# A change to a kernel

A Trainium2 kernel in raw Bass. Each change is traced through the code before it is run; then its result is given, and at the end why.

## The inputs

From the reference program:

~~~python
kernel_name = 'mk_seq_preln_d1_jaxref_r4_13ca23'
~~~

The reference program's inputs, by name, type and shape:

~~~text
L0_attn_x: float32 [8, 512, 256]
L0_attn_wq: float32 [256, 256]
L0_attn_wk: float32 [256, 256]
L0_attn_wv: float32 [256, 256]
L0_attn_wo: float32 [256, 256]
L0_attn_wg1: float32 [256, 128]
L0_attn_wg2: float32 [128, 256]
L0_attn_norm_w: float32 [256]
L0_ffn_centroids: float32 [8, 256]
L0_ffn_ln_g: float32 [8, 256]
L0_ffn_ln_b: float32 [8, 256]
L0_ffn_w1: float32 [8, 1024, 256]
L0_ffn_b1: float32 [8, 1024]
L0_ffn_w2: float32 [8, 256, 1024]
L0_ffn_b2: float32 [8, 256]
~~~

## The kernel

This version passes the check below. Parts that the changes do not touch are left out, as marked.

~~~python
from contextlib import ExitStack
from collections import namedtuple
import numpy as np
import concourse.bass as bass
from concourse import mybir
ALU = mybir.AluOpType
ACT = mybir.ActivationFunctionType
F32 = mybir.dt.float32
BF16 = mybir.dt.bfloat16
F32R = mybir.dt.float32r
I32 = mybir.dt.int32
U8 = mybir.dt.uint8
AX_X = mybir.AxisListType.X
P = 128
EPS = 1e-5
Step = namedtuple("Step", "half par of")
def before(s, n):
    v = s.par - n
    return Step(s.half + v // s.of, v % s.of, s.of)
def number(s):
    return s.half * s.of + s.par
def need(eng, sem, per, s, k):
    base = per * s.par + k + 1
    if not isinstance(s.half, int):
        eng.wait_ge(sem, s.half * (s.of * per) + base)
    elif s.of * per * s.half + base > 1:
        eng.wait_ge(sem, s.of * per * s.half + base)
# ... lines 28 to 30 left out
def build_program(nc, x, wq, wk, wv, wo, wg1, wg2, norm_w, centroids_t, ln_g, ln_b, w1_t, b1, w2_t, b2, out):
    NSEQ, T, D = x.shape
    G1 = wg1.shape[1]
    E = b2.shape[0]
    F = w1_t.shape[1] // (E * (D // P))
    TJ = T // P
    DC = D // P
    H = D // P
    NCH = H * TJ
    FC = F // P
# ... lines 41 to 44 left out
    LEVELS = 7
    MASKED = 5
    HALF = P // 2
# ... lines 48 to 51 left out
    EARLY = NSEQ - 3
    SLOTS = 4
    NA = 3 * SLOTS
    PAIRS = NCH // 2
# ... lines 56 to 60 left out
    with ctx:
        def sb(name, shape, dt):
            return ctx.enter_context(nc.sbuf_tensor(name, shape, dt))
        def sem(name):
            return ctx.enter_context(nc.semaphore(name))
# ... lines 66 to 71 left out
        class Layout:
            def __init__(self, at, end):
                self.at, self.end = at, end
            def take(self, n):
                self.at += n
                assert self.at <= self.end, (self.at, self.end)
                return arena[:, self.at - n:self.at]
# ... lines 79 to 118 left out
        wo_sb = lay.take(DC * D)
        lay2 = Layout(lay.at, ARENA - TJ * RW)
        row_sb = Layout(ARENA - TJ * RW, ARENA).take(TJ * RW)
        mask_f = x1[:, 0:LEVELS * 2 * HALF]
# ... lines 123 to 128 stand in the diff
        lay3.at = dead_at - F
        h_low = lay3.take_rounded("h_low", F)
# ... lines 131 to 152 left out
        b2_sb = arena[:, h_at + F:h_at + F + E * D]
        assert h_at + F + E * D <= dead_at - F
        ident = sb("ident", [P, P], F32)
        ones = sb("ones", [P, P], F32)
# ... lines 157 to 164 stand in the diff
        b_col = sb("b_col", [P, E * DC], F32)
        b1_col = sb("b1_col", [P, E * FC], F32)
# ... lines 167 to 183 left out
        bank_a = [ctx.enter_context(nc.psum_tensor(f"bank_a{i}", [P, 512], F32)) for i in range(2)]
        bank_l = [ctx.enter_context(nc.psum_tensor(f"bank_l{i}", [P, 512], F32)) for i in range(2)]
        bank_b = [ctx.enter_context(nc.psum_tensor(f"bank_b{i}", [P, 512], F32)) for i in range(2)]
# ... lines 187 to 189 left out
        s_row_out = [sem(f"rows_stored{i}") for i in range(2)]
# ... lines 191 to 200 left out
        s_small = sem("small_loaded")
        s_w1 = [sem(f"w1_loaded{i}") for i in range(SLOTS)]
        s_w2 = sem("w2_loaded")
        s_b2 = sem("b2_loaded")
# ... lines 205 to 217 left out
        s_xn = sem("xn_ready")
# ... lines 219 to 235 left out
        s_at0 = sem("attn_diag_set")
# ... lines 237 to 239 left out
        s_pick = sem("level_picked")
        s_wide = sem("wide_levels_picked")
# ... lines 242 to 244 left out
        s_state = sem("state_ready")
        s_o = sem("o_done")
        s_og = sem("o_gated")
# ... lines 248 to 266 left out
        s_idx = sem("indices_ready")
        s_put = sem("put_ready")
        s_rows = [sem(f"rows_gathered{i}") for i in range(SLOTS)]
        s_zt = sem("z_transposed")
        s_xl = sem("xl_ready")
        s_h = sem("h_done")
        s_hb = sem("h_biased")
        s_hr = sem("h_ready")
        s_whi = sem("w2_high_ready")
        s_wlo = sem("w2_low_ready")
        s_hlo = sem("h_low_ready")
# ... lines 278 to 280 left out
        s_out = [sem(f"rows_out{i}") for i in range(SLOTS)]
        s_mask = sem("mask_made")
# ... lines 283 to 295 left out
        def keys(buf, h=None):
            n = PAIRS if h is None else PAIRS // H
            return strided(buf, 0 if h is None else h * n * PAIR, [PAIR, n], [K_ODD - K_EVEN, 2], [1, P])
        def queries(buf):
            return strided(buf, Q_EVEN, [PAIR, PAIRS], [1, 2 * P])
# ... lines 301 to 306 stand in the diff
            return strided(buf, m * PAIR + Q_EVEN + h, [Q_ODD - Q_EVEN - h, 2], [2 * h, P // (2 * h)], [1, h])
        def updated(buf, h, l, second):
# ... lines 309 to 328 left out
        def need_apart(eng, sem, per, s, k):
            need(eng, sem, per, s, k)
            eng.sem_inc(s_held, 1)
# ... lines 332 to 339 left out
        def expert_of(t):
            if isinstance(t.half, int):
                return tile_expert[0:1, number(t):number(t) + 1]
            return tile_expert[0:1, bass.ds(number(t), 1)]
# ... lines 344 to 351 left out
        LAST_BUT_ONE, LAST_SEQ = Step(NSEQ // 2 - 1, 0, 2), Step(NSEQ // 2 - 1, 1, 2)
        def tile(n):
            return Step(n // SLOTS, n % SLOTS, SLOTS)
        def rounds(eng, turn):
            with eng.Fori(NA // SLOTS, LAST - 1) as r:
                for i in range(SLOTS):
                    turn(Step(r, i, SLOTS))
            for i in range((LAST - 1) * SLOTS, TILES):
                turn(Step(i // SLOTS, i % SLOTS, SLOTS))
        def in_parts(t):
# ... lines 362 to 367 stand in the diff
        def _(sp):
            sp.dma_start(tiles(x_sb[0]), x_t[0]).then_inc(s_x[0], 16)
            sp.dma_start(wk_sb.rearrange("p (c n) -> p c n", c=DC), wk.rearrange("(c p) n -> p c n", p=P)).then_inc(s_wk, 16)
            sp.dma_start(wq_sb.rearrange("p (c n) -> p c n", c=DC), wq.rearrange("(c p) n -> p c n", p=P)).then_inc(s_wq, 16)
            sp.dma_start(tiles(x_sb[1]), x_t[1]).then_inc(s_x[1], 16)
            sp.dma_start(wo_sb.rearrange("p (c n) -> p c n", c=DC), wo.rearrange("(c p) n -> p c n", p=P)).then_inc(s_wo_in, 16)
            sp.dma_start(norm_col[:, :], norm_w).then_inc(s_wo_in, 16)
            sp.dma_start(cent_sb[:, :], centroids_t).then_inc(s_small, 16)
            sp.dma_start(g_col[:, :], ln_g).then_inc(s_small, 16)
            sp.dma_start(b_col[:, :], ln_b).then_inc(s_small, 16)
            sp.dma_start(b1_col[:, :], b1).then_inc(s_small, 16)
            for e in range(E):
                w = slice(e * FC * D, (e + 1) * FC * D)
                sp.dma_start(w2_sb[:, w], w2_t[:, w]).then_inc(s_w2, 16)
            def step(a, b, c, nxt):
                ahead = before(nxt, -1) if nxt is not None else None
                if ahead is not None and number(ahead) < NSEQ:
                    need_apart(sp, s_xn, TJ, a, TJ)
                    sp.dma_start(tiles(x_sb[ahead.par]), seq_rows(x_t, ahead)).then_inc(s_x[ahead.par], 16)
                if a is None:
                    need(sp, s_o, 2, c, 2)
                    need(sp, s_og, 2, c, 2)
# ... lines 390 to 397 stand in the diff
                    need_apart(sp, s_zn, TJ, b, 0)
                    need_apart(sp, s_base, TJ, b, 0)
                    need_apart(sp, s_t2, DC, b, 0)
                    need_apart(sp, s_mom["u"], TJ, b, 0)
                    sp.dma_start(tiles(x_res), seq_rows(x_t, b)).then_inc(s_xres, 16)
            def fetch_w1(t):
                p = t.par
                if isinstance(t.half, int):
                    sp.wait_ge(s_idx, 1 if number(t) < NA else 3)
                e = sp.value_load(expert_of(t), min_val=0, max_val=E - 1)
# ... lines 408 to 416 stand in the diff
            start_at_one(pool, [*s_ve.values(), *s_neg.values(), *s_rstd.values(), *s_shift.values(), s_sloti, s_tree, s_qk, s_q0, s_bscale])
            made = 0
# ... lines 419 to 442 left out
            def make_masks():
                pool.memset(mask_f, 1.0).then_inc(s_setup, 1)
                for side in range(2):
                    pool.wait_ge(s_setup, made + 1 + side * 2 * LEVELS)
# ... lines 447 to 456 left out
                pool.wait_ge(s_setup, made + 1 + 4 * LEVELS)
                pool.sem_inc(s_mask, 1)
            def norm(n, s):
                need_apart(pool, s_mom[n], TJ, s, TJ)
                pool.tensor_scalar(neg_mean[n][:, :], mom[n][:, :, 0], -1.0, None, ALU.mult).then_inc(s_neg[n], 1)
                pool.tensor_scalar(var_eps[n][:, :], mom[n][:, :, 1], EPS, None, ALU.add).then_inc(s_ve[n], 1)
                need(pool, s_ve[n], 1, s, 1)
                pool.tensor_tensor(rstd[n][:, :], var_eps[n][:, :], minus_half[:, 0:TJ], ALU.pow).then_inc(s_rstd[n], 1)
                need(pool, s_rstd[n], 1, s, 1)
                need(pool, s_neg[n], 1, s, 1)
                pool.tensor_tensor(shift[n][:, :], neg_mean[n][:, :], rstd[n][:, :], ALU.mult).then_inc(s_shift[n], 1)
            def double_norm(s):
                need_apart(pool, s_mom["u"], TJ, s, TJ)
                pool.tensor_scalar(neg_mean["u"][:, :], mom["u"][:, :, 0], -1.0, None, ALU.mult).then_inc(s_neg["u"], 1)
                pool.tensor_scalar(var_eps["u"][:, 0:TJ], mom["u"][:, :, 1], EPS, None, ALU.add).then_inc(s_ve["u"], 1)
                pool.tensor_scalar(var_eps["u"][:, TJ:2 * TJ], mom["u"][:, :, 1], 1.0 + EPS, EPS * EPS, ALU.mult,
                                   ALU.add).then_inc(s_ve["u"], 1)
# ... lines 474 to 477 left out
                pool.tensor_tensor(shift["u"][:, :].rearrange("p (two j) -> p two j", two=2),
                                   neg_mean["u"][:, :].unsqueeze(1).broadcast_to([P, 2, TJ]),
                                   rstd["u"][:, :].rearrange("p (two j) -> p two j", two=2), ALU.mult).then_inc(s_shift["u"], 1)
                pool.tensor_scalar(base_scale[:, :], rstd["u"][:, 0:TJ], 1.0, None, ALU.add).then_inc(s_bscale, 1)
            def scatter_rows(c):
# ... lines 483 to 487 left out
                need_apart(pool, s_base, TJ, c, TJ)
                need_apart(pool, s_alpha, 1, c, 1)
                for j in range(TJ):
                    t = n * TJ + j
# ... lines 492 to 509 stand in the diff
                    need(pool, s_state, 5, before(a, 2), 5)
                    for l in range(1, LEVELS + 1):
                        if l > 1:
                            need(pool, s_tree, LEVELS, a, l - 1)
                        two = tree(dec, l - 1).rearrange("p (n two) -> p n two", two=2)
                        pool.tensor_tensor(tree(dec, l), two[:, :, 0], two[:, :, 1], ALU.mult).then_inc(s_tree, 1)
# ... lines 516 to 518 left out
                    pool.tensor_tensor(split_chunks(qk), split_chunks(q_raw), keys(kq[a.par]), ALU.mult).then_inc(s_qk, 1)
# ... lines 520 to 522 left out
                    need(pool, s_aff, 1, c, 0)
                    double_norm(c)
# ... lines 525 to 531 stand in the diff
                    need(pool, s_o, 2, before(a, 2), 2)
                    pool.tensor_tensor(queries(kq[a.par]), q_raw.rearrange("p (m s) -> p m s", s=2 * P),
                                       tree(dec, 0).rearrange("p (m s) -> p m s", s=2 * P), ALU.mult).then_inc(s_q0, 1)
            def gather(n):
                p = n % SLOTS
                need(pool, s_yo, 1, Step(n // SLOTS - 1, p, SLOTS), 1)
                pool.indirect_dma_start(out=gathered[p].bitcast(I32), out_offset=None, in_=rows,
                                        in_offset=bass.IndirectOffsetOnAxis(ap=take_idx[:, n:n + 1], axis=0)).then_inc(s_rows[p], 16)
            def target(n):
                p = n % SLOTS
                pool.wait_ge(s_rows[p], 16 * (n // SLOTS) + 16)
                pool.tensor_scalar(put_of[:, n:n + 1], gathered[p][:, 2 * D + 1:2 * D + 2], skip[:, n:n + 1], None, ALU.add).then_inc(s_put, 1)
# ... lines 544 to 549 left out
            def turn(n):
                target(n)
                if n + SLOTS < TILES:
                    pool.wait_ge(s_put, n + 1)
                    gather(n + SLOTS)
                scatter(n)
            norm("x", Step(0, 0, 2))
# ... lines 557 to 567 stand in the diff
            for n in range(NA - SLOTS, TILES):
                turn(n)
            for p in range(SLOTS):
                pool.wait_ge(s_out[p], 16 * ((TILES - p + SLOTS - 1) // SLOTS))
        @block.scalar
        def _(act):
# ... lines 574 to 579 left out
            def mix(b, l, h):
# ... lines 581 to 583 left out
                for odd in range(2):
                    if l > 0:
                        need(act, s_up, 2 * H * LEVELS, b, 2 * (H * (l - 1) + h) + odd + 1)
                    copy(mixed_to(k_mix[l % 2], h, l, odd), mixed_from(kq[b.par], h, l, odd)).then_inc(s_mix, 1)
            def wide_pick(b, l):
                h = 2 ** l
                need(act, s_lev, H * LEVELS, b, H * l + H)
                if l == MASKED:
                    need(act, s_at0, H, b, H)
# ... lines 593 to 599 stand in the diff
                               scale=rstd[n][:, j:j + 1]).then_inc(done, 1)
            def x_norm(a):
# ... lines 602 to 606 left out
            def xn_copy(a, i):
# ... lines 608 to 610 left out
                copy(xn_high[:, i * T:(i + 1) * T], bank_a[i][:, :]).then_inc(s_xnt, 1)
            def k_sigmoid(a, h):
# ... lines 613 to 615 left out
                act.activation(keys(kq[a.par], h), split_chunks(bank_a[h][:, :]), ACT.Sigmoid).then_inc(s_k, 1)
# ... lines 617 to 622 left out
            def q_sigmoid(a, h):
# ... lines 624 to 627 left out
                act.activation(q_raw[:, h * T:(h + 1) * T], bank_a[h][:, :], ACT.Sigmoid).then_inc(s_qs, 1)
# ... lines 629 to 637 left out
            def k_tok_copies(b):
                need(act, s_k7, 1, b, 1)
                need(act, s_kv, 2, b, 0)
                copy(k_tok[:, 0:512], bank_b[0][:, :]).then_inc(s_kt, 1)
                copy(k_tok[:, 512:768], bank_b[1][:, 0:256]).then_inc(s_kt, 1)
# ... lines 643 to 647 left out
            def v_copy(a, j):
# ... lines 649 to 651 left out
                copy(tiles(v_sb[a.par])[:, j], bank_a[j % 2][:, 0:D]).then_inc(s_v, 1)
            def gate_sigmoid(a, j):
# ... lines 654 to 656 left out
                act.activation(tiles(gate[a.par])[:, j], bank_a[j % 2][:, D:2 * D], ACT.Sigmoid).then_inc(s_gate, 1)
# ... lines 658 to 662 left out
            def rows_of(c, js=range(TJ)):
# ... lines 664 to 666 left out
                if n > 0:
                    act.wait_ge(s_row_out[n > EARLY], 16 * TJ * (n - EARLY if n > EARLY else n))
# ... lines 669 to 674 left out
            def step(a, b, c, nxt):
                def of(s, f, *args):
                    if s is not None:
                        f(s, *args)
# ... lines 679 to 694 left out
                of(a, q_sigmoid, 0)
                of(c, o_copy, 0)
# ... lines 697 to 702 stand in the diff
                of(b, wide_pick, 5)
                of(a, q_sigmoid, 1)
# ... lines 705 to 707 left out
                    of(a, v_copy, j)
                    of(a, gate_sigmoid, j)
# ... lines 710 to 715 stand in the diff
                of(c, rows_of, range(2))
                of(nxt, xn_copy, 0)
# ... lines 718 to 720 left out
            def gains(t):
                if isinstance(t.half, int):
                    act.wait_ge(s_idx, 1 if number(t) < NA else 3)
                e = act.value_load(expert_of(t), min_val=0, max_val=E - 1)
# ... lines 725 to 731 stand in the diff
                for i in range(2):
                    need(act, s_hb, 2, t, i + 1)
                    w = slice(i * F // 2, (i + 1) * F // 2)
                    act.activation((h_high if in_parts(t) else h_act)[:, w], h_sb[:, w], ACT.Relu).then_inc(s_hr, 1)
            def high_part(t):
# ... lines 737 to 741 left out
                copy(w2_high[t.par % 2], w2_of(e)).then_inc(s_whi, 1)
            def turn(t):
                relu(t)
                if exists(before(t, -1)) and in_parts(before(t, -1)):
                    high_part(before(t, -1))
                if exists(before(t, -2)):
                    gains(before(t, -2))
# ... lines 749 to 754 left out
            copy(wg1_t, bank_b[1][:, 0:DC * P]).then_inc(s_w1tc, 1)
            for i in range(DC):
                xn_copy(Step(0, 0, 2), i)
            act.wait_ge(s_wv, 16)
            copy(vg_half(wvg_high, 0), wv_sb).then_inc(s_whigh, 1)
# ... lines 760 to 784 stand in the diff
        def _(pe):
            start_at_one(pe, [s_tp, s_kz, s_qz, s_vg, s_dz, s_lev, s_k7, s_kv, s_o, s_ot, s_y, s_t2, s_affz, s_rank, s_zt, s_h, s_ye])
            def level(b, l, h):
                buf = kq[b.par]
# ... lines 789 to 798 stand in the diff
                need(pe, s_xn, TJ, a, TJ)
                need(pe, s_at0, H, a, 0)
# ... lines 801 to 833 left out
            def diagonal(a, h):
                need(pe, s_qk, 1, a, 1)
                need(pe, s_v, TJ, a, h + 3)
                need(pe, s_gate, TJ, a, h + 3)
# ... lines 838 to 844 stand in the diff
                        m = pe.transpose(bank_b[n // 4][:, n % 4 * P:(n % 4 + 1) * P],
                                         chunk(kq[b.par], h, c, KEY), ident[:, :])
# ... lines 847 to 859 left out
            def outputs(b, half, between=None):
# ... lines 861 to 863 left out
                for c in (2 * half, 2 * half + 1):
                    for h in range(H):
# ... lines 866 to 872 left out
                        if (c % 2, h) == (1, H - 1):
                            m.then_inc(s_o, 1)
# ... lines 875 to 877 left out
            def o_transposes(c, i):
                if i == 0:
                    need(pe, s_aff, 1, c, 0)
                else:
                    need(pe, s_x1t, DC, c, 0)
                    need(pe, s_slot, 2, c, 0)
                for j in range(TJ):
                    need(pe, s_on, TJ, c, TJ if i else j + 1)
                    m = pe.transpose(bank_c[i][:, j * P:(j + 1) * P], tiles(o_sb)[:, j, i * P:(i + 1) * P], ident[:, :])
                m.then_inc(s_ot, 1)
# ... lines 888 to 909 left out
            def ranks(c):
                need(pe, s_route, 6, c, 6)
                need(pe, s_x1t, DC, c, DC)
                if number(c) in (EARLY - 1, NSEQ - 1):
                    pe.matmul(bank_c[1][:, E * TJ:E * (TJ + 1)], ones[:, :], upto5[:, :, TJ], start=True, stop=True).then_inc(s_total, 1)
                pe.matmul(bank_c[1][:, 0:E * TJ], earlier, hot5[:, :, 1:TJ + 1], start=True, stop=False)
                pe.matmul(bank_c[1][:, 0:E * TJ], ones[:, :], upto5[:, :, 0:TJ], start=False, stop=True).then_inc(s_rank, 1)
            def step(a, b, c, nxt):
                def of(s, f, *args):
                    if s is not None:
                        f(s, *args)
                if b is not None and isinstance(b.half, int) and number(b) == 0:
                    pe.wait_ge(s_wo, DC)
                    pe.wait_ge(s_small, 64)
# ... lines 924 to 942 left out
                of(a, q_proj, 0, 1)
# ... lines 944 to 949 stand in the diff
                of(c, out_proj, 0, 0)
# ... lines 951 to 954 left out
                of(b, level, 6, 0)
# ... lines 956 to 967 stand in the diff
                    x1_transposes(c)
# ... lines 969 to 979 left out
                of(nxt, transposes, 1)
            def z_transposes(t):
                p = t.par
# ... lines 983 to 994 stand in the diff
                        m = pe.matmul(bank_a[k // 4][:, k % 4 * P:(k % 4 + 1) * P], w1_now[t.par][:, i * F + k * P:i * F + (k + 1) * P],
                                      xl_t[t.par % 2][:, i * P:(i + 1) * P], start=(i == 0), stop=(i == DC - 1))
                    if k % 4 == 3:
                        m.then_inc(s_h, 1)
            def down(t):
                p = t.par % 2
                if isinstance(t.half, int):
                    pe.wait_ge(s_idx, 1 if number(t) < NA else 3)
                e = pe.value_load(expert_of(t), min_val=0, max_val=E - 1)
                need(pe, s_yb, 1, before(t, 2), 1)
                for k in range(FC):
                    if k % 4 == 0:
                        need(pe, s_hr, 2, t, k // 4 + 1)
                    m = pe.matmul(bank_l[p][:, 0:D], h_act[:, k * P:(k + 1) * P], w2_sb[:, bass.ds(e * (FC * D) + k * D, D)],
                                  start=(k == 0), stop=(k == FC - 1))
                m.then_inc(s_ye, 1)
# ... lines 1011 to 1027 left out
            def turn(t):
                if exists(before(t, -1)):
                    up(before(t, -1))
                if exists(before(t, -2)):
                    z_transposes(before(t, -2))
                if in_parts(t):
                    down_in_parts(t)
                else:
                    down(t)
# ... lines 1037 to 1044 left out
            for i in range(DC):
                m = pe.matmul(bank_b[0][:, i * D:(i + 1) * D], wg1_t[:, i * P:(i + 1) * P], wg2_sb, start=True, stop=True)
            m.then_inc(s_w12, 1)
            pe.wait_ge(s_whigh, 2)
# ... lines 1049 to 1077 stand in the diff
        def _(dve):
            start_at_one(dve, [*s_stat.values(), *s_mom.values(), s_xlo, s_f0, s_q, s_up, s_pick, s_state, s_og,
                               s_x1, s_at0, s_aff, s_best, s_route, s_slot, s_hb, s_yb, s_yo])
# ... lines 1081 to 1091 left out
            def x_stats(a):
                dve.wait_ge(s_x[a.par], a.half * 16 + 16)
                need(dve, s_mom["x"], TJ, a, 0)
                stats("x", x_sb[a.par], a)
            def xn_low_part(a, i):
# ... lines 1097 to 1099 left out
                dve.tensor_tensor(xn_low[:, x], bank_a[i][:, :], xn_high[:, x], ALU.subtract).then_inc(s_xlo, 1)
            def update(b, l, h):
                need(dve, s_lev, H * LEVELS, b, H * l + h + 1)
                if l > 0:
                    need(dve, s_tree, LEVELS, b, l)
                    need(dve, s_up, 2 * H * LEVELS, b, 2 * (H * (l - 1) + h + 1))
                for second in range(2):
# ... lines 1107 to 1120 stand in the diff
                need(dve, s_dz, H, a, h + 1)
                dve.tensor_tensor(attn_t[a.par][:, h * T:(h + 1) * T].rearrange("p (n t) -> p n t", t=P),
                                  bank_a[h][:, :].rearrange("p (n t) -> p n t", t=P),
                                  ident[:, :].unsqueeze(1).broadcast_to([P, TJ, P]), ALU.mult).then_inc(s_at0, 1)
            def affinities(c):
                need(dve, s_rstd["u"], 1, c, 1)
                need(dve, s_affz, 1, c, 1)
                dve.tensor_tensor(by_e(aff[:, :]), by_e(bank_c[0][:, 0:TJ * E]),
                                  rstd["u"][:, 0:TJ].unsqueeze(2).broadcast_to([P, TJ, E]), ALU.mult).then_inc(s_aff, 1)
# ... lines 1130 to 1132 left out
            def route(c):
# ... lines 1134 to 1140 left out
                dve.scalar_tensor_tensor(out=by_e(is_max), in0=by_e(is_max), scalar=-float(E), in1=over_j(iota_e[:, :]),
                                         op0=ALU.mult, op1=ALU.add).then_inc(s_route, 1)
# ... lines 1143 to 1148 left out
                dve.scalar_tensor_tensor(out=hot5[:, :, 1:TJ + 1].rearrange("p e j -> p j e"), in0=over_j(iota_e[:, :]),
                                         scalar=-float(E), in1=over_e(first), op0=ALU.add, op1=ALU.is_equal).then_inc(s_route, 1)
                need(dve, s_route, 6, c, 5)
                dve.tensor_tensor_scan(out=upto, data0=carry, data1=hot, initial=0.0, op0=ALU.mult, op1=ALU.add).then_inc(s_route, 1)
# ... lines 1153 to 1171 left out
            def tile_experts(t0, n):
# ... lines 1173 to 1177 left out
                dve.tensor_copy(tile_expert[:, t0:t0 + n], picked_e).then_inc(s_idx, 1)
# ... lines 1179 to 1188 left out
            def early_tables():
# ... lines 1190 to 1192 left out
                dve.tensor_scalar(take_idx[:, 0:NA], column_of(4, NA), row_at[:, 1:2], None, ALU.add).then_inc(s_idx, 1)
# ... lines 1194 to 1197 left out
            def last_tables(part):
# ... lines 1199 to 1206 left out
                else:
# ... lines 1208 to 1212 left out
                    dve.tensor_tensor(take_idx[:, NA:TS], row, last_row, ALU.min).then_inc(s_idx, 1)
# ... lines 1214 to 1216 left out
                    dve.tensor_scalar(skip[:, NA:TS], row, float(SKIP), None, ALU.mult).then_inc(s_idx, 1)
            def slots(c):
# ... lines 1219 to 1226 left out
                dve.tensor_reduce(slot_f[:, n * TJ:(n + 1) * TJ], by_e(place), AX_X, ALU.add).then_inc(s_slot, 1)
            def centre():
                dve.wait_ge(s_csum, 1)
                cent = cent_sb[:, :].rearrange("p (c e) -> p c e", e=E)
                dve.scalar_tensor_tensor(out=cent, in0=bank_c[0][:, 0:E].unsqueeze(1).broadcast_to([P, DC, E]), scalar=-1.0 / D,
                                         in1=cent, op0=ALU.mult, op1=ALU.add).then_inc(s_cent, 1)
# ... lines 1233 to 1241 left out
            def residual(c, half):
                need(dve, s_y, 2, c, half + 1)
                if half == 0:
                    dve.wait_ge(s_xres, number(c) * 16 + 16)
# ... lines 1246 to 1249 left out
                dve.tensor_tensor(x1[:, w], bank_c[half][:, :], x_res[:, w], ALU.add).then_inc(s_x1, 1)
            def states(b):
                need(dve, s_kv, 2, b, 1)
                f7 = tree(decay[b.par], LEVELS)
                dve.tensor_copy(state[:, 0:D], bank_b[0][:, 0:D]).then_inc(s_state, 1)
                for c in range(1, TJ - 1):
                    for h in range(H):
# ... lines 1257 to 1261 left out
                        dve.scalar_tensor_tensor(out=state[:, n * P:(n + 1) * P], in0=state[:, (n - H) * P:(n - H + 1) * P],
                                                 scalar=f7[:, h * TJ + c:h * TJ + c + 1],
                                                 in1=bank_b[n // 4][:, n % 4 * P:(n % 4 + 1) * P],
                                                 op0=ALU.mult, op1=ALU.add).then_inc(s_state, 1)
            def gating(b, i):
                if i == 0:
                    need(dve, s_gate, TJ, b, TJ)
                    need(dve, s_ot, DC, b, 0)
                need(dve, s_o, 2, b, i + 1)
# ... lines 1271 to 1276 stand in the diff
                        f(s, *args)
                def output(b, affinities_of=None, diagonal_of=None):
# ... lines 1279 to 1285 left out
                    of(b, gating, 1)
                def level(l):
# ... lines 1288 to 1296 stand in the diff
                    sums("o", o_sb, (2, 3))
                    moments("o", c)
# ... lines 1299 to 1309 left out
                if c is not None:
                    for half in range(2):
                        residual(c, half)
                        if a is None:
# ... lines 1314 to 1319 stand in the diff
                        sums("u", x1, range(TJ))
# ... lines 1321 to 1326 stand in the diff
                    sums("o", o_sb, (2, 3))
# ... lines 1328 to 1334 stand in the diff
                    centre()
# ... lines 1336 to 1346 stand in the diff
            dve.wait_ge(s_whigh, 2)
            dve.tensor_tensor(wq_low, wq_sb, wq_high, ALU.subtract).then_inc(s_wlow, 1)
# ... lines 1349 to 1355 left out
            dve.wait_ge(s_wo_in, 32)
            for i in range(DC):
# ... lines 1358 to 1375 stand in the diff
                need(dve, s_ye, 1, t, 1)
                need(dve, s_yo, 1, t, 0)
                dve.tensor_tensor(y_sb, bank_l[p % 2][:, 0:D], b2_sb[:, bass.ds(e * D, D)], ALU.add).then_inc(s_yb, 1)
                need(dve, s_yb, 1, t, 1)
                if not isinstance(t.half, int) or t.half > 0:
                    dve.wait_ge(s_out[p], t.half * 16)
                dve.scalar_tensor_tensor(out=y_out[p], in0=y_sb, scalar=gathered[p][:, 2 * D:2 * D + 1],
                                         in1=gathered[p][:, D:2 * D], op0=ALU.mult, op1=ALU.add).then_inc(s_yo, 1)
            def w2_low_part(t):
                e = dve.value_load(expert_of(t), min_val=0, max_val=E - 1)
                need(dve, s_whi, 1, t, 1)
                dve.tensor_tensor(w2_low[t.par % 2], w2_of(e), w2_high[t.par % 2], ALU.subtract).then_inc(s_wlo, 1)
            def h_low_part(t, n):
# ... lines 1389 to 1392 left out
                dve.scalar_tensor_tensor(out=h_low[:, w], in0=h_sb[:, w], scalar=0.0, in1=h_high[:, w],
                                         op0=ALU.max, op1=ALU.subtract).then_inc(s_hlo, 1)
            def turn(t):
                one = before(t, -1) if exists(before(t, -1)) else None
                if in_parts(t):
                    finish(before(t, 1))
                    for n in range(2):
                        h_low_part(t, n)
                    if one is not None:
                        for n in range(2):
                            bias_h(one, n)
                        w2_low_part(one)
                    return
                if one is not None:
                    bias_h(one, 0)
                if not isinstance(t.half, int) or number(t) > 0:
                    finish(before(t, 1))
                if one is not None:
                    bias_h(one, 1)
                    if in_parts(one):
                        w2_low_part(one)
            c = LAST_SEQ
# ... lines 1415 to 1439 stand in the diff
def kernel(**inputs):
    import concourse.bacc as bacc
# ... lines 1442 to 1449 left out
    E, F, D = g["ffn_w1"].shape
# ... lines 1451 to 1468 left out
~~~

## The check

Each version is built for the chip and then run in the instruction-level simulator with its race detector on. The run must end, and the outputs must be finite and agree with the reference within bounds. A version can fail by a data race, a semaphore race, a deadlock, NaN or inf, wrong values, a read of memory that it has not written, or a refusal by the build. The simulator fills memory that was never written with NaN and refuses most reads of bytes that still belong to an earlier tile. The race detector takes semaphore waits and drains, with what follows from them, as order. Queue order serves between TensorE's matmuls and transposes, except in the row-tile case below; on another engine it does not order a compute instruction's write after an earlier compute instruction's read, whatever the distance. It also counts as data races, when nothing orders them, two engines on one PSUM bank and 32-partition quadrant, reads included; two matmuls from different row tiles of one tiling mode into one bank and quadrant; and two Pool instructions in which different Q7 cores both read or both write the same 16 partitions, the cores being counted from each operand's start partition. A wait on an engine's compute instruction covers its earlier compute instructions. Most reads of SBUF or PSUM bytes last written under another tensor's name are refused, padding included.

## Change 1, to the kernel above

~~~diff
--- before.py
+++ after.py
@@ -123,6 +123,7 @@
         lay3 = Layout(0, dead_at)
         w1_now = [lay3.take(DC * F) for _ in range(SLOTS)]
         gathered = [lay3.take(RW + 2)[:, 0:RW] for _ in range(SLOTS)]
+        xl_0 = lay3.take(DC * P)
         h_sb = lay3.take(F)
         h_act = lay3.take(F)
         h_at = lay3.at - F
@@ -157,8 +158,8 @@
         masks = sb("masks", [P, LEVELS * NCH * HALF], U8)
         y_out = [k_mix[i // 2][:, i % 2 * D:(i % 2 + 1) * D] for i in range(SLOTS)]
         over_masks = masks[:, :].bitcast(F32)
-        xl_t = [over_masks[:, i * DC * P:(i + 1) * DC * P] for i in range(2)]
-        y_sb = over_masks[:, 2 * DC * P:2 * DC * P + D]
+        xl_t = [xl_0, over_masks[:, 0:DC * P]]
+        y_sb = over_masks[:, DC * P:DC * P + D]
         norm_col = sb("norm_col", [P, DC], F32)
         cent_sb = sb("cent_sb", [P, DC * E], F32)
         g_col = sb("g_col", [P, E * DC], F32)
@@ -301,6 +302,8 @@
         def chunk(buf, h, c, which):
             at = (h * TJ // 2 + c // 2) * PAIR + which[c % 2]
             return buf[:, at:at + P]
+        LEVEL_BANK = [bank_l[0], bank_l[1], bank_b[0], bank_b[1], bank_b[0], bank_b[1], bank_b[0]]
+        PICKS = [2, 3, 4, 0, 1]
         KEY, QUERY = (K_EVEN, K_ODD), (Q_EVEN, Q_ODD)
         def level_queries(buf, m, l):
             h = 2 ** l
@@ -362,6 +365,8 @@
             return not isinstance(t.half, int) or number(t) >= NA
         def w2_of(e):
             return w2_sb[:, bass.ds(e * (FC * D), FC * D)]
+        def z_bank(t):
+            return bank_a[0] if isinstance(t.half, int) and number(t) == 0 else bank_b[0]
         def exists(t):
             return not isinstance(t.half, int) or number(t) < TILES
         @block.sync
@@ -390,8 +395,12 @@
                     need(sp, s_state, 5, c, 5)
                     need(sp, s_dz, H, b, H)
                     need(sp, s_q0, 1, b, 1)
-                    for n in range(SLOTS):
+                    fetch_w1(tile(0))
+                    for p in range(SLOTS):
+                        sp.wait_ge(s_rows[p], 16)
+                    for n in range(1, SLOTS):
                         fetch_w1(tile(n))
+                    sp.dma_start(b2_sb, b2.rearrange("e f -> (e f)").partition_broadcast(P)).then_inc(s_b2, 16)
                 if b is not None:
                     if number(b) == 0:
                         sp.wait_ge(s_mask, 2)
@@ -408,9 +417,9 @@
                 need(sp, s_h, 2, before(t, SLOTS), 2)
                 sp.dma_start(w1_now[p], w1_t[:, bass.ds(e * (DC * F), DC * F)]).then_inc(s_w1[p], 16)
             pipeline(sp, step)
-            sp.dma_start(b2_sb, b2.rearrange("e f -> (e f)").partition_broadcast(P)).then_inc(s_b2, 16)
             for n in range(SLOTS, NA):
                 fetch_w1(tile(n))
+            sp.wait_ge(s_idx, 3)
             rounds(sp, fetch_w1)
         @block.gpsimd
         def _(pool):
@@ -492,18 +501,25 @@
                     pool.indirect_dma_start(out=rows, out_offset=bass.IndirectOffsetOnAxis(ap=slot_i[:, t:t + 1], axis=0),
                                             in_=tiles(row_sb, RW)[:, j].bitcast(I32), in_offset=None).then_inc(s_row_out[n >= EARLY], 16)
             def step(a, b, c, nxt):
+                if a is None:
+                    pool.wait_ge(s_idx, 2)
+                    need(pool, s_o, 2, c, 2)
+                    need(pool, s_og, 2, c, 2)
+                    need(pool, s_state, 5, c, 5)
+                    pool.wait_ge(s_row_out[0], 16 * TJ * EARLY)
+                    for n in range(2):
+                        gather(n)
                 if c is not None and b is not None:
                     need(pool, s_on, TJ, c, 0)
                     norm("o", c)
                 if c is not None and number(c) > 0:
                     scatter_rows(before(c, 1))
                 if a is None:
-                    pool.wait_ge(s_idx, 2)
-                    need(pool, s_o, 2, c, 2)
-                    need(pool, s_state, 5, c, 5)
-                    pool.wait_ge(s_row_out[0], 16 * TJ * EARLY)
-                    for n in range(SLOTS):
+                    for n in range(2, SLOTS):
                         gather(n)
+                if b is None:
+                    need(pool, s_xn, TJ, nxt, 0)
+                    norm("x", nxt)
                 if a is not None:
                     dec = decay[a.par]
                     need(pool, s_f0, H, a, H)
@@ -525,7 +541,7 @@
                 if a is None:
                     need(pool, s_on, TJ, b, 0)
                     norm("o", b)
-                if nxt is not None:
+                if nxt is not None and b is not None:
                     need(pool, s_xn, TJ, nxt, 0)
                     norm("x", nxt)
                 if a is not None:
@@ -557,11 +573,12 @@
             make_masks()
             pipeline(pool, step)
             scatter_rows(LAST_BUT_ONE)
+            turn(0)
             double_norm(LAST_SEQ)
-            for n in range(4):
+            for n in range(1, 5):
                 turn(n)
             scatter_rows(LAST_SEQ)
-            for n in range(4, NA - SLOTS):
+            for n in range(5, NA - SLOTS):
                 turn(n)
             pool.wait_ge(s_row_out[1], 16 * TJ * (NSEQ - EARLY))
             pool.wait_ge(s_idx, 5)
@@ -593,7 +610,7 @@
                 for odd in range(2):
                     for n in range(HALF // h):
                         p0 = (2 * n + odd) * h
-                        scores = bank_l[l % 2][p0:p0 + h, :].rearrange("p (m two s) -> p m two s", m=PAIRS, two=2)[:, :, odd, n * h:(n + 1) * h]
+                        scores = LEVEL_BANK[l][p0:p0 + h, :].rearrange("p (m two s) -> p m two s", m=PAIRS, two=2)[:, :, odd, n * h:(n + 1) * h]
                         copy(strided(attn_t[b.par][p0:p0 + h, :], (P if odd else h) + n * 2 * h, [2 * P, PAIRS], [1, h]), scores).then_inc(s_wide, 1)
             def normed(n, dst, src, s, j, done):
                 act.activation(dst, tiles(src)[:, j], ACT.Identity, bias=shift[n][:, j:j + 1],
@@ -697,6 +714,9 @@
                 of(b, mix, 4, 1)
                 of(c, o_copy, 1)
                 of(a, one_minus_k, 1)
+                if a is None:
+                    act.wait_ge(s_small, 64)
+                    gains(tile(0))
                 for l in (5, 6):
                     for h in range(H):
                         of(b, mix, l, h)
@@ -710,6 +730,8 @@
                 of(c, x1_copies)
                 of(a, v_copy, TJ - 1)
                 of(a, gate_sigmoid, TJ - 1)
+                if a is None:
+                    relu(tile(0))
                 of(nxt, x_norm)
                 of(a, mix, 0, 0)
                 of(a, mix, 0, 1)
@@ -725,7 +747,7 @@
                 need(act, s_zt, 1, t, 1)
                 need(act, s_h, 2, before(t, 2), 2)
                 for i in range(DC):
-                    act.activation(xl_t[t.par % 2][:, i * P:(i + 1) * P], bank_b[0][:, i * P:(i + 1) * P], ACT.Identity,
+                    act.activation(xl_t[t.par % 2][:, i * P:(i + 1) * P], z_bank(t)[:, i * P:(i + 1) * P], ACT.Identity,
                                    bias=b_col[:, bass.ds(e * DC + i, 1)], scale=g_col[:, bass.ds(e * DC + i, 1)]).then_inc(s_xl, 1)
             def relu(t):
                 need(act, s_ye, 1, t, 0)
@@ -760,25 +782,23 @@
             act.wait_ge(s_w12, 1)
             copy(vg_half(wvg_high, 1), bank_b[0][:, :].rearrange("p (c n) -> p c n", c=DC)).then_inc(s_whigh, 1)
             pipeline(act, step)
-            act.wait_ge(s_small, 64)
             act.sem_inc(s_whi, 1 + NA)
             need(act, s_pick, 2 * MASKED, LAST_SEQ, 2 * MASKED)
-            gains(tile(0))
             gains(tile(1))
             for j in range(TJ):
                 o_norm(LAST_SEQ, j)
-            relu(tile(0))
+            gains(tile(2))
+            relu(tile(1))
             for i in range(DC):
                 o_copy(LAST_SEQ, i)
-            gains(tile(2))
-            turn(tile(1))
-            relu(tile(2))
+            gains(tile(3))
+            turn(tile(2))
             x1_copies(LAST_SEQ)
-            gains(tile(4))
+            turn(tile(3))
             rows_of(LAST_SEQ)
-            turn(tile(3))
+            turn(tile(4))
             alphas(LAST_SEQ)
-            for n in range(4, NA):
+            for n in range(5, NA):
                 turn(tile(n))
             rounds(act, turn)
         @block.tensor
@@ -789,10 +809,14 @@
                 if l == 0:
                     need(pe, s_q0, 1, b, 1)
                 need(pe, s_mix, 2 * H * LEVELS, b, 2 * (H * l + h + 1))
-                if l <= MASKED + 1:
-                    need(pe, s_pick, 2 * MASKED, b, 2 * max(l - 1, 0))
+                if l < 2:
+                    need(pe, s_pick, 2 * MASKED, b, 0)
+                elif l < 4:
+                    need(pe, s_og, 2, b, 0)
+                else:
+                    need(pe, s_pick, 2 * MASKED, b, 2 * PICKS.index(l - 2) + 2)
                 for m in range(h * PAIRS // H, (h + 1) * PAIRS // H):
-                    bank = bank_l[l % 2][:, m * P:(m + 1) * P].rearrange("p (two n h) -> p two n h", two=2, h=2 ** l)
+                    bank = LEVEL_BANK[l][:, m * P:(m + 1) * P].rearrange("p (two n h) -> p two n h", two=2, h=2 ** l)
                     ins = pe.matmul(bank, k_mix[l % 2][:, m * P:(m + 1) * P], level_queries(buf, m, l), start=True, stop=True)
                 ins.then_inc(s_lev, 1)
             def transposes(a, i):
@@ -838,7 +862,7 @@
                 pe.matmul(bank_a[h][:, :], ones[:, :], qk[:, h * T:(h + 1) * T], start=True, stop=True).then_inc(s_dz, 1)
             def k_transposes(b):
                 need(pe, s_up, 2 * H * LEVELS, b, 2 * H * LEVELS)
-                need(pe, s_og, 2, b, 0)
+                need(pe, s_wide, 6, b, 6)
                 for c in range(TJ - 1):
                     for h in range(H):
                         n = c * H + h
@@ -944,6 +968,9 @@
                 of(b, level, 3, 1)
                 of(c, o_transposes, 0)
                 of(c, o_transposes, 1)
+                if a is None:
+                    need(pe, s_at0, H, b, H)
+                    z_transposes(tile(0))
                 of(b, level, 4, 0)
                 of(a, q_proj, 1, 0)
                 of(b, level, 4, 1)
@@ -956,12 +983,17 @@
                 of(c, out_proj, 1, 1)
                 of(b, level, 6, 1)
                 of(a, q_proj, 1, 1)
+                if a is None:
+                    need(pe, s_at0, H, b, H)
+                    up(tile(0), range(FC // 2))
                 if b is None:
                     pe.wait_ge(s_whigh, 4)
                     pe.wait_ge(s_wlow, 4)
                 of(a, v_gate, 0)
                 of(b, k_transposes)
                 of(a, v_gate, 1)
+                if a is None:
+                    up(tile(0), range(FC // 2, FC))
                 of(b, key_values)
                 of(a, v_gate, 2)
                 if a is None:
@@ -983,12 +1015,12 @@
                 pe.wait_ge(s_rows[p], t.half * 16 + 16)
                 need(pe, s_xl, DC, t, 0)
                 for i in range(DC):
-                    m = pe.transpose(bank_b[0][:, i * P:(i + 1) * P], gathered[p][:, i * P:(i + 1) * P], ident[:, :])
+                    m = pe.transpose(z_bank(t)[:, i * P:(i + 1) * P], gathered[p][:, i * P:(i + 1) * P], ident[:, :])
                 m.then_inc(s_zt, 1)
-            def up(t):
+            def up(t, ks=range(FC)):
                 need(pe, s_xl, DC, t, DC)
                 pe.wait_ge(s_w1[t.par], t.half * 16 + 16)
-                for k in range(FC):
+                for k in ks:
                     if k % 4 == 0:
                         need(pe, s_hb, 2, before(t, 1), k // 4 + 1)
                     for i in range(DC):
@@ -1049,29 +1081,29 @@
             pe.wait_ge(s_wlow, 2)
             pipeline(pe, step)
             c = LAST_SEQ
-            need(pe, s_og, 2, c, 2)
-            z_transposes(tile(0))
+            need(pe, s_og, 2, c, 1)
             z_transposes(tile(1))
-            ranks(LAST_BUT_ONE)
-            need(pe, s_at0, H, c, H)
-            up(tile(0))
-            o_transposes(c, 0)
-            o_transposes(c, 1)
             pe.wait_ge(s_w2, 16 * E)
             need(pe, s_pick, 2 * MASKED, c, 2 * MASKED)
             need(pe, s_wide, 6, c, 6)
-            turn(tile(0))
+            down(tile(0))
+            ranks(LAST_BUT_ONE)
+            up(tile(1))
+            z_transposes(tile(2))
+            o_transposes(c, 0)
+            o_transposes(c, 1)
+            turn(tile(1))
             for half in range(2):
                 for j in range(2):
                     out_proj(c, half, j)
-            turn(tile(1))
+            turn(tile(2))
             x1_transposes(c)
-            turn(tile(2))
+            turn(tile(3))
             for n in range(DC * TJ):
                 affinity(c, n)
-            turn(tile(3))
+            turn(tile(4))
             ranks(c)
-            for n in range(4, NA):
+            for n in range(5, NA):
                 turn(tile(n))
             rounds(pe, turn)
         @block.vector
@@ -1107,14 +1139,15 @@
                     half = updated(kq[b.par], h, l, second)
                     dve.tensor_tensor(half, half, factor(decay[b.par], h, l, second), ALU.mult).then_inc(s_up, 1)
             def pick(b, l):
-                if l == 0:
+                n = PICKS.index(l)
+                if n == 0:
                     need_apart(dve, s_at0, H, b, H)
                 else:
-                    need_apart(dve, s_pick, 2 * MASKED, b, 2 * l)
+                    need_apart(dve, s_pick, 2 * MASKED, b, 2 * n)
                 for odd in range(2):
                     m0 = (2 * l + odd) * PAIRS * HALF
                     mask = masks[:, m0:m0 + PAIRS * HALF].rearrange("p (m n h) -> p m n h", m=PAIRS, h=2 ** l)
-                    scores = bank_l[l % 2][:, :].rearrange("p (m two s) -> p m two s", m=PAIRS, two=2)[:, :, odd, :]
+                    scores = LEVEL_BANK[l][:, :].rearrange("p (m two s) -> p m two s", m=PAIRS, two=2)[:, :, odd, :]
                     dve.copy_predicated(picked(attn_t[b.par], l, odd), mask, scores.rearrange("p m (n h) -> p m n h", h=2 ** l)).then_inc(s_pick, 1)
             def attn_diagonal(a, h):
                 need(dve, s_o, 2, before(a, 2), 2)
@@ -1271,6 +1304,18 @@
                 w = slice(i * 512, i * 512 + 512)
                 dve.scalar_tensor_tensor(out=o_sb[:, w], in0=bank_b[i][:, :], scalar=QSCALE, in1=gate[b.par][:, w],
                                          op0=ALU.mult, op1=ALU.mult).then_inc(s_og, 1)
+            def bias_h(t, n):
+                if isinstance(t.half, int) and n == 0:
+                    dve.wait_ge(s_idx, 1 if number(t) < NA else 3)
+                e = dve.value_load(expert_of(t), min_val=0, max_val=E - 1)
+                need(dve, s_hr, 2, t, 0)
+                if in_parts(t):
+                    need(dve, s_hlo, 2, before(t, 1), n + 1)
+                need(dve, s_h, 2, t, n + 1)
+                b = b1_col[:, bass.ds(e * FC + n * FC // 2, FC // 2)]
+                dve.tensor_tensor(h_sb[:, n * 512:(n + 1) * 512].rearrange("p (k t) -> p k t", t=P),
+                                  bank_a[n][:, :].rearrange("p (k t) -> p k t", t=P),
+                                  b.unsqueeze(2).broadcast_to([P, FC // 2, P]), ALU.add).then_inc(s_hb, 1)
             def step(a, b, c, nxt):
                 def of(s, f, *args):
                     if s is not None:
@@ -1288,9 +1333,11 @@
                     of(b, update, l, 0)
                     if l == 0 and b is not None:
                         of(a, xn_low_part, 1)
-                    if 0 < l <= MASKED:
+                    if l - 1 in PICKS[0:3]:
                         of(b, pick, l - 1)
                     of(b, update, l, 1)
+                if b is None:
+                    of(nxt, x_stats)
                 level(0)
                 if c is not None and b is not None:
                     need(dve, s_og, 2, c, 2)
@@ -1314,6 +1361,11 @@
                             need(dve, s_x1, 2, c, half + 1)
                             sums("u", x1, (2 * half, 2 * half + 1))
                 of(a, q_mult, 1)
+                if b is None:
+                    dve.wait_ge(s_mask, 1)
+                    dve.tensor_copy(masks[:, :].rearrange("p (l m s) -> p l m s", m=PAIRS, s=HALF),
+                                    mask_f.rearrange("p (l s) -> p l s", s=HALF).unsqueeze(2).broadcast_to([P, 2 * LEVELS, PAIRS, HALF])).then_inc(s_mask, 1)
+                    dve.wait_ge(s_mask, 2)
                 if c is not None:
                     if a is not None:
                         need(dve, s_x1, 2, c, 2)
@@ -1321,6 +1373,10 @@
                     moments("u", c)
                 if a is None:
                     states(b)
+                    for l in PICKS[3:]:
+                        pick(b, l)
+                    for n in range(2):
+                        bias_h(tile(0), n)
                     output(b, c)
                     route(c)
                     need(dve, s_og, 2, b, 2)
@@ -1328,7 +1384,10 @@
                     moments("o", b)
                     return
                 of(b, states)
-                of(nxt, x_stats)
+                if b is not None:
+                    of(nxt, x_stats)
+                for l in PICKS[3:]:
+                    of(b, pick, l)
                 if nxt is None:
                     early_tables()
                 if b is not None and c is None:
@@ -1336,11 +1395,6 @@
                 output(b, c, a)
                 of(c, route)
                 of(nxt, xn_low_part, 0)
-                if b is None:
-                    dve.wait_ge(s_mask, 1)
-                    dve.tensor_copy(masks[:, :].rearrange("p (l m s) -> p l m s", m=PAIRS, s=HALF),
-                                    mask_f.rearrange("p (l s) -> p l s", s=HALF).unsqueeze(2).broadcast_to([P, 2 * LEVELS, PAIRS, HALF])).then_inc(s_mask, 1)
-                    dve.wait_ge(s_mask, 2)
             x_stats(Step(0, 0, 2))
             dve.wait_ge(s_whigh, 1)
             dve.tensor_tensor(wk_low, wk_sb, wk_high, ALU.subtract).then_inc(s_wlow, 1)
@@ -1358,18 +1412,6 @@
                 dve.tensor_scalar(wo_sb[:, i * D:(i + 1) * D], wo_sb[:, i * D:(i + 1) * D], norm_col[:, i:i + 1], None,
                                   ALU.mult).then_inc(s_wo, 1)
             pipeline(dve, step)
-            def bias_h(t, n):
-                if isinstance(t.half, int) and n == 0:
-                    dve.wait_ge(s_idx, 1 if number(t) < NA else 3)
-                e = dve.value_load(expert_of(t), min_val=0, max_val=E - 1)
-                need(dve, s_hr, 2, t, 0)
-                if in_parts(t):
-                    need(dve, s_hlo, 2, before(t, 1), n + 1)
-                need(dve, s_h, 2, t, n + 1)
-                b = b1_col[:, bass.ds(e * FC + n * FC // 2, FC // 2)]
-                dve.tensor_tensor(h_sb[:, n * 512:(n + 1) * 512].rearrange("p (k t) -> p k t", t=P),
-                                  bank_a[n][:, :].rearrange("p (k t) -> p k t", t=P),
-                                  b.unsqueeze(2).broadcast_to([P, FC // 2, P]), ALU.add).then_inc(s_hb, 1)
             def finish(t):
                 p = t.par
                 e = dve.value_load(expert_of(t), min_val=0, max_val=E - 1)
@@ -1415,25 +1457,28 @@
             dve.sem_inc(s_wlo, 1 + NA)
             dve.sem_inc(s_hlo, 1 + 2 * NA)
             slots(LAST_BUT_ONE)
+            bias_h(tile(1), 0)
+            dve.wait_ge(s_b2, 16)
+            need(dve, s_pick, 2 * MASKED, c, 2 * MASKED)
+            finish(tile(0))
+            bias_h(tile(1), 1)
             for n in range(2):
-                bias_h(tile(0), n)
-            turn(tile(0))
+                bias_h(tile(2), n)
             for half in range(2):
                 residual(c, half)
                 need(dve, s_x1, 2, c, half + 1)
                 sums("u", x1, (2 * half, 2 * half + 1))
             moments("u", c)
-            dve.wait_ge(s_b2, 16)
-            turn(tile(1))
             turn(tile(2))
+            turn(tile(3))
             affinities(c)
             route(c)
-            turn(tile(3))
+            turn(tile(4))
             slots(c)
             for part in range(3):
-                turn(tile(4 + part))
+                turn(tile(5 + part))
                 last_tables(part)
-            for n in range(7, NA):
+            for n in range(8, NA):
                 turn(tile(n))
             rounds(dve, turn)
             finish(tile(TILES - 1))
~~~

### Trace

1. Hunks in order.
- Layout: `xl_0` (DC*P columns) goes into `lay3` before `h_sb`, so `h_sb`, `h_act` and `b2_sb` shift. `xl_t[1]` and `y_sb` move down inside `over_masks`.
- `LEVEL_BANK`, `PICKS` and `z_bank` are new.
- SP: `fetch_w1(tile(0))`, four `s_rows` waits, the other fetches and the `b2_sb` load all in the last step; `s_idx` 3 before `rounds`.
- Pool: gathers 0 and 1 first, with an added `s_og` wait; `norm("x", nxt)` early when `b is None`; `turn(0)` before `double_norm(LAST_SEQ)`.
- ACT: bank in `wide_pick`; `gains`/`relu` of tile 0 inside the last step; tail shifted by one tile.
- PE: bank and waits in `level`, `s_wide` wait in `k_transposes`, `z_transposes`/`up` of tile 0 in the last step, tail shifted.
- DVE: pick order, `bias_h` moved up and used in the step, `x_stats` and the mask copy moved in the first step, tail shifted.

2. Space and names. From the code DC=H=2, TJ=4, FC=8 fit (`bank_b` as two 256-wide halves, `512:768` of k_tok), so D=256, T=512, F=1024, NCH=8, PAIRS=4. `masks` is 7*8*64=3584 bytes, 896 fp32 columns; `xl_t[1]` takes 0:256 and `y_sb` 256:512, inside. `xl_0` lies in the arena, whose total does not grow. The assertion `h_at + F + E * D <= dead_at - F` now has 256 fewer columns of room; `dead_at` is left out, so that sum cannot be formed.

3. Level banks. Can `level` overwrite scores not yet picked? Levels 0 and 1 use `bank_l` and wait for all 10 picks of the previous sequence. Levels 2 and 3 use `bank_b` and wait `need(pe, s_og, 2, b, 0)`, the previous gating. Level 4 (b0) waits for 2*PICKS.index(2)+2 = 2, pick 2 done; level 5 (b1) for 4, pick 3; level 6 (b0) for 6, pick 4. Each wait matches the last reader of its bank.

4. Does each pick see finished scores? `level(l)` on DVE runs `update(b, l, 0)`, which waits `s_lev` H*l+1, then pick l-1 for l=3,4,5. PE finishes both heads of l-1 before head 0 of l. Picks 0 and 1 run after `states`, far behind level 6. The `s_pick` self-waits use the index: 0 takes the `s_at0` branch, then 2, 4, 6, 8.

5. `k_transposes` rewrites `bank_b` after levels 5 and 6. Level 5 gives 2*2 wide copies and level 6 gives 1*2: six in all. `need(pe, s_wide, 6, b, 6)` covers ACT's reads; the dropped `s_og` wait is already met at level 2. Could it block? ACT must reach wide pick 6 before needing `v_gate(a, 1)`. `wide_pick(5)` and `q_sigmoid(a, 1)` need only work before `k_transposes`; the call for level 6 lies in left-out lines 705 to 707.

6. `outputs` reads `attn_t`. Formerly level 6 waited for all ten picks; now it waits for six, and picks 0 and 1 come after `states`. Is there still a wait before `outputs`? Its three opening lines, 861 to 863, are left out. No printed line shows that `s_pick` is absent there, so this neither closes nor becomes a finding.

7. First step. `x_stats(nxt)` overwrites `mom["x"]`, which Pool's first `norm` read. The ACT prologue `xn_copy` already depends on `x_norm`, hence on `s_shift`; DVE's matching prologue lines are left out. Pool's early norm waits `need(pool, s_xn, TJ, nxt, 0)`, so `rstd` and `shift` are not overwritten under ACT. Its `s_mom` wait is met by DVE before anything in DVE needs Pool's step 0. The mask copy waits `s_mask` 1, which Pool raises before its pipeline, and the first pick is a step later.

8. Tile 0 inside the last step, bank side. `z_bank` gives `bank_a[0]`. Its last readers are the projections' ACT copies and `attn_diagonal`. `diagonal` waited for `s_v` and `s_gate` up to 4, and PE now waits `need(pe, s_at0, H, b, H)`. `up` overwrites `bank_a[0]` only after `s_xl` DC, so `gains` has read it. `bias_h` waits `s_h` n+1 before reading `bank_a[n]`.

9. Operands of tile 0. `gathered[0]`: PE waits `s_rows[0]` 16. `w1_now[0]`: `up` waits `s_w1[0]` 16. `b_col` and `g_col`: ACT waits `s_small` 64. `b1_col` reaches DVE through `s_h`, behind PE's own `s_small` wait. `b2_sb`: DVE waits `s_b2` 16 before `finish(tile(0))`. `h_sb` and `h_act` are written while LAST_SEQ is still active; what lay below those columns is left out (79 to 118). The printed waits at the first uses, on `s_o`, `s_og`, `s_state`, `s_dz` and `s_q0`, show the old buffers retired by sequence.

10. Deadlock in the last step. Pool's gathers 0 and 1 need `s_idx` 2 (`early_tables`, one step earlier) and rows of sequences up to NSEQ-4, scattered one step earlier too. SP's fetch of tile 0 precedes its `s_rows` waits. PE `z_transposes(0)` precedes level 4; ACT `gains(0)` follows mix 4, before mix 5. `relu(0)` waits for `s_hb`, from DVE after `states` and picks 0 and 1; `states` needs `key_values`, which follows the second half of `up(0)`, already unblocked. No cycle appears.

11. Tail. PE: z(1), down(0), ranks, up(1), z(2), o_transposes, turn(1). DVE: slots, bias(1,0), finish(0), bias(1,1), bias(2). `bias_h(2)` needs up(2) in PE turn(1) and `s_hr` of tile 1; ACT's relu(1) comes before `o_copy` and needs only bias(1). `down(1)` waits that relu; `out_proj` follows. z(4) in PE turn(2) needs gather(4): Pool's `turn(0)` needs only finish(0), and sits before `double_norm(LAST_SEQ)`, which needs residuals after PE turn(1). No loop.

12. Middle and end. z(5) in PE turn(3) needs gather(5), Pool turn(1), after finish(1) in DVE turn(2). DVE `affinities(c)` follows PE turn(3). `slots(c)` follows PE `ranks(c)` after turn(4). gather(8) needs finish(4) in DVE turn(5), after `slots`; Pool then scatters LAST_SEQ. `last_tables` parts follow turns 5, 6 and 7, and Pool waits `s_idx` 5 before turn(8), which gathers 12. SP now waits `s_idx` 3 before the dynamic loop; ACT's gains(13) in turn(11) waits for it as well.

13. Late reuse. `down(0)` writes `bank_l[0]` after `s_pick` 10 and `s_wide` 6. `xl_t[1]` and `y_sb` lie over `masks`; ACT and DVE both wait for ten picks first. z(1) on `bank_b[0]` waits `s_og` 1, the read of that bank; z(2) follows `s_xl` of tile 1. `y_out[0]` over `k_mix[0]` follows `s_ye`, behind level 6 on PE.

14. Weighing. No printed line fails. The riskiest new access is the reuse of `bank_b` by levels 2 to 6 between gating and `k_transposes`; it closes by `need(pe, s_og, 2, b, 0)`, `2 * PICKS.index(l - 2) + 2` and `need(pe, s_wide, 6, b, 6)`. The doubt left is a data race from unseen lines: the pick wait in `outputs`, and the old tenants of the shifted `h_sb`, `h_act` and `b2_sb`. The forecast is a pass.

Verdict before the run: it passes the check (chance of passing: 64 in 100).

### Result

The version passed the check.

## Why change 1 passed

A near version deadlocked:

~~~text
DeadlockException: Deadlock detected!
simulate(): machine quiescent with 8 timeline(s) still parked — deadlock:
  Core 0: PE waits for ACT, ACT waits for PE.
  The program has branches, so an instruction said to be still to come may never run.
  Core 0: PE is stuck at I-11553 (FusedRegOps, just before kernel.py:1038): h_ready (Sem206) is 1 and must be >= 2. ACT I-3119 (Activation, kernel.py:755) would add 1, but comes 6 instructions after I-3098, where ACT is stuck; 43 more instructions would add to it.
[cut]
~~~

From that version to this one:

~~~diff
--- before.py
+++ after.py
@@ -731,4 +731,6 @@
                 of(a, v_copy, TJ - 1)
                 of(a, gate_sigmoid, TJ - 1)
+                if a is None:
+                    relu(tile(0))
                 of(nxt, x_norm)
                 of(a, mix, 0, 0)
~~~

The easiest place to break is the hand-over of tile 0 at the end of the pipeline. PE's tail runs `down(tile(0))` before `up(tile(1))` and `z_transposes(tile(2))`. `down` waits `need(pe, s_hr, 2, t, k // 4 + 1)`, for tile 0 first the value 2, and `s_hr` stands at 1. Until `down(tile(0))` has run, only `relu(tile(0))` can raise it, and the change moves that call into ACT's last step, behind `if a is None:`. There its own waits are only on `s_hb`, and it queues behind `x1_copies(c)`, whose `s_t2` comes from `x1_transposes(c)`, ahead of `down(tile(0))` on PE; DVE supplies `s_hb` by `bias_h(tile(0), n)` after `states`, and both halves of `up(tile(0))` precede `key_values` on PE.

The near version lacks that call. Its message shows PE at `h_ready` 1, wanting 2, and ACT waiting for PE. ACT's tail goes `gains(tile(1))`, `o_norm`, `gains(tile(2))`, `relu(tile(1))`. `gains(tile(2))` waits `s_zt` from a transpose queued behind `down(tile(0))`, so ACT I-3098 is likely there, and I-3119 likely a `relu(tile(1))` activation. DVE's `bias_h(tile(1), 0)` would also want `s_hr` at 3.

The deciding rule, from the code: each engine issues in order, so an increment must not stand behind a wait that needs it. The bank waits of `LEVEL_BANK` hold too.

On a chip. No chip run of this version is shown, and a pass in the simulator leaves that open.

The trace in hindsight. Step 10 decided it: it followed `relu(0)` to `s_hb`, `states` and `up(0)` without a cycle, but did not name `down(0)` as the consumer of its count.

Step 11 is false in "needs only bias(1)": `relu` also has `need(act, s_ye, 1, t, 0)`, value 2 for tile 1, so `down(0)`, and it queues behind `gains(tile(2))`. It is also false in "needs only finish(0)": Pool's `turn(0)` waits `s_rows[0]` at 16 and queues behind `scatter_rows(LAST_BUT_ONE)`.

Steps 2, 5, 6, 7 and 9 rested partly on left-out lines. The pass settles, for the simulator, the arena assertion, the picks before `outputs`, the place of `wide_pick` 6 and the old tenants of `h_sb`, `h_act` and `b2_sb`.

To carry over. When a tile's stages are pulled from a tail into a pipeline's last step, check for every stage that its producing call moved on each engine, and that no in-order queue puts that producer behind a wait which its consumer must release.
